# A change to a kernel

A Trainium2 kernel in Tile. Each change is traced through the code before it is run; then its result is given, and at the end why.

## The inputs

From the reference program:

~~~python
kernel_name = 'mk_adj_preln_d2_adj_256_fd6e89'
def setup_inputs(seed: int = 0):
    np.random.seed(seed)
    _w = jnp.asarray
    def _rec_inputs():
        import jax
        import jax.numpy as jnp
        _gk = jax.random.key(seed)
        x = -0.0002928 + 1 * jax.random.normal(jax.random.fold_in(_gk, 1), (16, 1024, 256), jnp.float32)
        _a = jax.random.bernoulli(jax.random.fold_in(_gk, 2), 0.0078125, (1024, 1024))
        _a = jnp.logical_or(_a, jnp.swapaxes(_a, -1, -2))
        _a = jnp.logical_or(_a, jnp.eye(1024, dtype=bool))
        _af = _a.astype(jnp.float32)
        _af = _af * jax.random.uniform(jax.random.fold_in(_gk, 3), (1024, 1024), jnp.float32, 0.05, 5.06092)
        adj = _af
        return x, adj
    x, adj = _rec_inputs()
    def _L0_gnn_setup():
        import jax, jax.numpy as jnp
        import numpy as np
        HEADS = 4
        key = jax.random.key(seed)
        k1, k2, k3 = jax.random.split(key, 3)
        B, N, C = (16, 1024, 256)
        x = jax.random.normal(k1, (B, N, C), dtype=jnp.float32)
        para = jnp.ones((1, C, 32, 32), dtype=jnp.float32)
        adj = jax.random.normal(k2, (N, N), dtype=jnp.float32)
        kv_w = jax.random.normal(k3, (C, 2 * C), dtype=jnp.float32) * 0.02
        return {'x': x, 'para': para, 'adj': adj, 'kv_w': kv_w}
    _L0_gnn_all = _L0_gnn_setup()
    _L0_gnn_in = {k: v for k, v in _L0_gnn_all.items() if k in ('para', 'kv_w', )}
    del _L0_gnn_all
    def _L1_gnn_setup():
        import jax, jax.numpy as jnp
        import numpy as np
        EPS = 1e-05
        def _batchnorm(x, gamma, beta):
            mu = jnp.mean(x, axis=0)
            var = jnp.var(x, axis=0)
            return (x - mu) * jax.lax.rsqrt(var + EPS) * gamma + beta
        key = jax.random.key(seed)
        ks = jax.random.split(key, 4)
        b, n, d, h, o = (32, 2048, 256, 512, 256)
        features = jax.random.normal(ks[0], (b, n, d), dtype=jnp.float32)
        A = jax.random.uniform(ks[1], (n, n), dtype=jnp.float32)
        lim1 = float(np.sqrt(6.0 / (d + h)))
        W1 = jax.random.uniform(ks[2], (h, d), minval=-lim1, maxval=lim1, dtype=jnp.float32)
        b1 = jnp.zeros((h,), jnp.float32)
        lim2 = float(np.sqrt(6.0 / (h + o)))
        W2 = jax.random.uniform(ks[3], (o, h), minval=-lim2, maxval=lim2, dtype=jnp.float32)
        b2 = jnp.zeros((o,), jnp.float32)
        g1 = jnp.ones((h,), jnp.float32)
        be1 = jnp.zeros((h,), jnp.float32)
        g2 = jnp.ones((o,), jnp.float32)
        be2 = jnp.zeros((o,), jnp.float32)
        return {'features': features, 'A': A, 'W1': W1, 'b1': b1, 'g1': g1, 'be1': be1, 'W2': W2, 'b2': b2, 'g2': g2, 'be2': be2}
    _L1_gnn_all = _L1_gnn_setup()
    _L1_gnn_in = {k: v for k, v in _L1_gnn_all.items() if k in ('W1', 'b1', 'g1', 'be1', 'W2', 'b2', 'g2', 'be2', )}
    del _L1_gnn_all
    return {
        "x": x,
        "adj": adj,
        "L0_gnn_para": _L0_gnn_in["para"],
        "L0_gnn_kv_w": _L0_gnn_in["kv_w"],
        "L1_gnn_W1": _L1_gnn_in["W1"],
        "L1_gnn_b1": _L1_gnn_in["b1"],
        "L1_gnn_g1": _L1_gnn_in["g1"],
        "L1_gnn_be1": _L1_gnn_in["be1"],
        "L1_gnn_W2": _L1_gnn_in["W2"],
        "L1_gnn_b2": _L1_gnn_in["b2"],
        "L1_gnn_g2": _L1_gnn_in["g2"],
        "L1_gnn_be2": _L1_gnn_in["be2"],
    }
~~~

## The kernel

This version passes the check below. Parts that the changes do not touch are left out, as marked.

~~~python
import math
from contextlib import ExitStack
import concourse.bass as bass
import concourse.tile as tile
from concourse import mybir
from concourse.bass import ts
from concourse.masks import make_identity
from concourse._compat import with_exitstack
F32 = mybir.dt.float32
AF = mybir.ActivationFunctionType
ALU = mybir.AluOpType
AX = mybir.AxisListType
PSUM = bass.MemoryType.PSUM
DRAM = bass.MemoryType.DRAM
P = 128
# ... lines 16 to 35 left out
    g2: bass.AP,
    be2: bass.AP,
    out: bass.AP,
    flag: bass.AP,
):
    nc = tc.nc
    B, N, C = x.shape
    HD = C // HEADS
    F1 = W1.shape[0]
    NC = N // P
    CC = C // P
    FC = F1 // P
    NH = N // 512
    TT = B * N // 512
    SCALE = (1.0 + 1e-06) / (math.sqrt(HD) + 1e-06)
    const = ctx.enter_context(tc.tile_pool(name="fconst", bufs=1))
# ... lines 52 to 57 stand in the diff
    make_identity(nc, ident)
    ones = const.tile([P, 32], F32, tag="ones", name="f_ones")
    nc.vector.memset(ones, 1.0)
    mhalf = const.tile([P, NC], F32, tag="mhalf", name="f_mhalf")
    nc.vector.memset(mhalf, -0.5)
    def column(src, n, name):
        t = const.tile([P, n], F32, tag=name, name=f"f_{name}")
        nc.gpsimd.dma_start(t, src.rearrange("(f p) -> p f", p=P))
        return t
    b1_t, g1_t, be1_t = column(b1, FC, "b1"), column(g1, FC, "g1"), column(be1, FC, "be1")
    b2_t, g2_t, be2_t = column(b2, CC, "b2"), column(g2, CC, "g2"), column(be2, CC, "be2")
    lasting = ctx.enter_context(tc.tile_pool(name="flasting", bufs=1))
    LASTING = ["z"] * 4 + [None] * 2 + ["w2n", "w2T"]
    st1 = const.tile([P, FC, TT, 6], F32, tag="st1", name="f_st1")
    RECS = HEADS * 512 // 32
    most = const.tile([32, RECS], F32, tag="most", name="f_most")
# ... lines 74 to 76 left out
    class BatchNorm:
# ... lines 78 to 83 left out
        def invert(self, f0, f1):
# ... lines 85 to 93 left out
            if self.offset is not None:
# ... lines 95 to 102 left out
    bn1 = BatchNorm(st1, FC, g1_t, be1_t, "bn1")
    zs = {}
    def relu_on(z, f2):
        for i in range(2):
            f = f2 + i
            nc.scalar.activation(
# ... lines 109 to 111 left out
                bias=bn1.t[:, f : f + 1],
                scale=bn1.s[:, f : f + 1],
            )
    def fetch(t, f2, z=None):
        if z is None:
            z = lasting.tile([P, 2, 512], F32, tag="z", name=f"f_z_{t}_{f2}", bufs=4)
        nc.sync.dma_start(z, z1_d[t][:, f2 : f2 + 2, :])
        return z
    def relu(t, f2):
        zs[t, f2] = fetch(t, f2)
        relu_on(zs[t, f2], f2)
    with ExitStack() as stage:
        ps_s = stage.enter_context(tc.tile_pool(name="fps_s", bufs=3, space=PSUM))
        ps_o = stage.enter_context(tc.tile_pool(name="fps_o", bufs=1, space=PSUM))
        ps_t = stage.enter_context(tc.tile_pool(name="fps_t", bufs=1, space=PSUM))
        big = stage.enter_context(tc.tile_pool(name="fbig", bufs=1))
        two = stage.enter_context(tc.tile_pool(name="ftwo", bufs=2))
        w4 = stage.enter_context(tc.tile_pool(name="fw4", bufs=5))
        pp = stage.enter_context(tc.tile_pool(name="fpp", bufs=NC))
        ow = stage.enter_context(tc.tile_pool(name="fow", bufs=1))
        small = stage.enter_context(tc.tile_pool(name="fsmall", bufs=2))
# ... lines 133 to 138 left out
        for c in range(NC):
            if LASTING[c] is None:
# ... lines 141 to 146 left out
            adj_t.append(t)
# ... lines 148 to 150 left out
        class Norm:
            def __init__(self, xt, name, sums=None):
                self.xt, self.sums = xt, sums
# ... lines 154 to 160 left out
            def stats(self, c0, c1):
                for c in range(c0, c1):
                    nc.vector.bn_stats(self.st[:, c, :], self.xt[:, c, :])
                for c in range(c0, c1):
                    nc.vector.bn_aggr(self.mv[:, c, :], self.st[:, c, :])
# ... lines 166 to 168 left out
            def relu(self, c0, c1):
                if c0 == 0:
                    nc.vector.scalar_tensor_tensor(
                        self.shift, self.mv[:, :, 0], -1.0, self.rstd, ALU.mult, ALU.mult
                    )
                    self.h = two.tile([P, NC, C], F32, tag="h", name=f"f_h_{self.name}")
                for c in range(c0, c1):
                    nc.scalar.activation(
# ... lines 177 to 179 left out
                        bias=self.shift[:, c : c + 1],
                        scale=self.rstd[:, c : c + 1],
                        accum_out=None if self.sums is None else self.sums[:, c : c + 1],
                    )
        norms, hs, sums_of, cols, rows, ws = {}, {}, {}, {}, {}, {}
        def prepare_start(b):
            sums_of[b] = small.tile([P, NC], F32, tag="sums", name=f"f_sums_{b}")
            norms[b] = Norm(xs[b], f"a{b}", sums_of[b])
            norms[b].stats(0, NC)
# ... lines 189 to 192 left out
        def prepare_row(b):
# ... lines 194 to 201 left out
            ps = ps_s.tile([P, NC, P], F32, tag="s", name=f"f_rps_{b}")
# ... lines 203 to 206 left out
            nc.scalar.copy(row, ps.rearrange("p c q -> p (c q)"))
        def weights(b, c):
            w = w4.tile([P, N], F32, tag="w4", name=f"f_w_{b}_{c}")
            nc.scalar.activation(
                w, rows[b], AF.Abs, bias=cols[b][:, c : c + 1], scale=0.5 / C
            )
            nc.scalar.activation(w, w, AF.Tanh)
            nc.vector.scalar_tensor_tensor(w, w, 1.0, adj_t[c], ALU.subtract, ALU.mult)
            ws[b, c] = w
        hTs = {}
        def turn_h(b, queue=nc.gpsimd):
            hTs[b] = []
            for d in range(CC):
                t = pp.tile([P, 4, NC, 32], F32, tag="acc", name=f"f_hQ_{b}_{d}", bufs=2)
# ... lines 221 to 224 left out
                to = pp.tile([P, N], F32, tag="p", name=f"f_hT_{b}_{d}")
# ... lines 226 to 231 left out
                hTs[b].append(to)
        def graph(b, between):
            gps = [ps_s.tile([P, N], F32, tag="s", name=f"f_gps_{b}_{d}") for d in range(CC)]
            hT = None
            para_t = []
            for c in range(NC):
                for step in between.get(c, ()):
                    step()
                if c == 5:
                    for d in range(CC):
                        t = w4.tile([P, N], F32, tag="w4", name=f"f_para_{b}_{d}")
                        nc.sync.dma_start(t, para_v[:, d, :])
                        para_t.append(t)
                w = ws.pop((b, c))
                for d in range(CC):
                    for g in range(NH):
# ... lines 248 to 256 left out
            for step in between.get(NC, ()):
# ... lines 258 to 261 left out
            for d in range(CC):
                ps = ps_s.tile([P, N], F32, tag="s", name=f"f_kps_{b}_{d}")
                for g in range(NH):
# ... lines 265 to 272 left out
                nc.scalar.copy(kT[:, d, :], ps)
                nc.vector.tensor_mul(qT[:, d, :], gps[d], para_t[d])
                nc.scalar.activation(qT[:, d, :], qT[:, d, :], AF.Relu, scale=-SCALE)
            for c4 in range(0, NC, 4):
                ps = ps_s.tile([P, 4, C], F32, tag="s", name=f"f_vps_{b}_{c4}")
# ... lines 278 to 286 left out
                nc.scalar.copy(v[:, c4 : c4 + 4, :], ps)
            return qT, kT, v
        def attention(b, qT, kT, v, hooks):
            steps = [(g, pair) for g in range(NH) for pair in range(HEADS // 2)]
            p_of, acc_of, oT_of, o_of, red_of = {}, {}, {}, {}, {}
            def scores(s, within=None):
                g, pair = steps[s]
                for m in range(NC):
                    ps = ps_s.tile([P, 2, 512], F32, tag="s", name=f"f_s_{b}_{s}_{m}")
# ... lines 296 to 304 left out
                    p = pp.tile([P, 2, 512], F32, tag="p", name=f"f_p_{b}_{s}_{m}")
                    nc.scalar.activation(p, ps, AF.Exp)
                    p_of[s, m] = p
                    if m == 1:
                        acc = pp.tile(
                            [P, 2, 512], F32, tag="acc", name=f"f_acc_{b}_{s}", bufs=2
                        )
                        nc.vector.tensor_add(acc, p_of[s, 0], p)
                        acc_of[s] = acc
# ... lines 314 to 317 left out
            def partial(s):
                g, pair = steps[s]
                t = ow.tile([P, 2, 16, 32], F32, tag="sums", name=f"f_sums_{b}_{s}")
# ... lines 321 to 328 left out
                nc.vector.tensor_reduce(red_of[g][:, pair], t, AX.X, ALU.add)
            def values(s):
                g, pair = steps[s]
                o_of[s] = ps_o.tile([P, 512], F32, tag="o", name=f"f_o_{b}_{s}")
# ... lines 333 to 342 left out
                if pair == 0:
                    oT_of[g] = ow.tile(
                        [P, HEADS // 2, 4, 4, 32], F32, tag="oT", name=f"f_oT_{b}_{g}", bufs=2
# ... lines 346 to 350 left out
            def finish(g):
                kept = {}
                def collect():
                    t = ow.tile([32, RECS, 4], F32, tag="parts", name=f"f_parts_{b}_{g}")
                    red = red_of.pop(g).rearrange("p h e j -> p (h e j)")
                    for a in range(4):
                        nc.scalar.copy(t[:, :, a], red[ts(a, 32), :])
                    kept["parts"] = t
                def invert():
                    t = small.tile([32, HEADS // 2, 2, 16], F32, tag="rec", name=f"f_rec_{b}_{g}")
                    every = t.rearrange("p h e j -> p (h e j)")
                    nc.vector.tensor_reduce(every, kept["parts"], AX.X, ALU.add)
# ... lines 363 to 365 left out
                    kept["rec"] = t
                def spread():
                    t = small.tile([P, HEADS // 2, 4, 4], F32, tag="recs", name=f"f_recs_{b}_{g}")
                    for a in range(4):
                        nc.scalar.copy(
                            t[ts(a, 32)].rearrange("p h j c -> p h c j"),
                            kept["rec"][:, :, a // 2].rearrange("p h (c j) -> p h c j", c=4),
                        )
                    kept["recs"] = t
                def scale():
                    oT = oT_of.pop(g)
                    blocks = oT.rearrange("p h j c i -> p (h j c) i")
                    nc.vector.tensor_mul(
                        blocks,
                        blocks,
                        kept["recs"]
# ... lines 382 to 385 left out
                    t = ow.tile(
                        [P, HEADS // 2, 4, 4, 32], F32, tag="att", name=f"f_att_{b}_{g}"
                    )
                    for a in range(4):
                        for j in range(4):
                            nc.sync.dma_start(
                                t[ts(j, 32), :, a].rearrange("r h c i -> r h (c i)"),
                                oT[ts(a, 32), :, j].rearrange("r h c i -> r h (c i)"),
                            )
                    kept["att"] = t
                def add():
                    here = xr[b][:, 4 * g : 4 * g + 4, :].rearrange("p c (h i) -> p c h i", i=32)
                    nc.vector.tensor_add(
                        here, here, kept["att"].rearrange("p h a c i -> p c (h a) i")
                    )
                return [collect, invert, spread, scale, add]
            first = finish(0)
            collect, invert, spread, scale, add = first
# ... lines 404 to 414 left out
            return [add] + finish(1)
        KH = NC // 2
        def block(k, j):
            return ahatT[:, KH * k : KH * (k + 1), ts(j, 512)]
        def third_tiles(b, k):
            return [
                pp.tile([P, 2, 512], F32, tag="p", name=f"f_t{k}_{b}_{i}") for i in range(KH // 2)
# ... lines 422 to 434 left out
                    nc.sync.dma_start(t_d[k][:, 2 * i : 2 * i + 2, :], made[k][i])
            return made
        def load_thirds(b):
            made = [third_tiles(b, k) for k in range(3)]
            for k in range(3):
                for i in range(KH // 2):
                    nc.sync.dma_start(made[k][i], t_d[k][:, 2 * i : 2 * i + 2, :])
            return made
        def linear1(b, h1, thirds, between):
            def a(i, k):
                return h1[:, KH * k : KH * (k + 1), ts(i, P)]
            def pair_of_sums(n):
                return pp.tile([P, 2, KH, P], F32, tag="acc", name=f"f_hs{n}_{b}", bufs=2)
            s12, s34 = pair_of_sums(1), pair_of_sums(3)
            s1, s2, s3, s4 = s12[:, 0], s12[:, 1], s34[:, 0], s34[:, 1]
            nc.vector.tensor_add(s1, a(1, 0), a(1, 1))
# ... lines 451 to 464 stand in the diff
            def resident(k, j):
                return lambda m: block(k, j)[:, m, :]
            def third(k):
                return lambda m: thirds[k][m // 2][:, m % 2, :]
            if b + 2 == B:
                spare = big.tile([P, 4, 512], F32, tag="v", name="f_u")
            else:
                spare = [
                    t[:, i]
                    for t in (
                        ow.tile([P, 2, 512], F32, tag="oT", name=f"f_u{n}_{b}", bufs=2)
                        for n in range(2)
                    )
                    for i in range(2)
                ]
            def kept(n):
                return spare[:, n] if b + 2 == B else spare[n]
# ... lines 482 to 515 stand in the diff
                ps = ps_s.tile([P, 2, 512], F32, tag="s", name=f"f_zps_{t}_{f2}")
                z = w4.tile([P, 2, 512], F32, tag="w4", name=f"f_z1_{t}_{f2}")
                for i in range(2):
                    f = f2 + i
                    for d in range(CC):
                        nc.tensor.matmul(
                            ps[:, i, :],
                            w1T[:, d, ts(f, P)],
                            aggT[:, d, :],
                            start=(d == 0),
                            stop=(d == CC - 1),
# ... lines 527 to 547 stand in the diff
                for g in range(NH):
                    linear1_out(b, g, agg[g], [0])
                bn1.invert(0, 2)
                bn1.affine(0, 2)
                linear1_out(b, 0, agg[0], [2])
                relu_on(zs[0, 0], 0)
# ... lines 554 to 560 stand in the diff
            xr[b] = load_x(b)
        def arrive(b):
            if b < B:
                xs[b] = load_x(b)
        ahatT = big.tile([P, NC, N], F32, tag="ahatT", name="f_ahatT")
        ROW = P // NC
        def columns(i):
            view = ahatT.rearrange("p m (i q) -> p m i q", i=NC)
            return view[:, :, :, ROW * i : ROW * (i + 1)]
        def as_columns(nodes):
            return nodes.rearrange("p (q i) -> p i q", i=NC)
        deg = small.tile([P, NC], F32, tag="deg", name="f_deg", bufs=1)
        rsum = small.tile([P, NC], F32, tag="rsum", name="f_rsum", bufs=1)
        diag = small.tile([P, NC], F32, tag="diag", name="f_diag", bufs=1)
        dinv = small.tile([P, NC], F32, tag="dinv", name="f_dinv", bufs=1)
        drow = []
        def turn_adj(i, copy):
            ps = ps_s.tile([P, NC, P], F32, tag="s", name=f"f_adjps_{i}")
            for m in range(NC):
                nc.tensor.transpose(ps[:, m, :], adj_t[i][:, ts(m, P)], ident)
            copy(columns(i), ps.rearrange("p m (q i) -> p m i q", i=NC))
        def unused(name):
            return pp.tile([P, N], F32, tag="p", name=f"f_unused_{name}")
# ... lines 584 to 591 left out
        def diagonal():
# ... lines 593 to 597 left out
            nc.vector.tensor_reduce(diag, on, AX.X, ALU.add)
# ... lines 599 to 602 left out
        def roots_row():
            t = pp.tile([P, N], F32, tag="p", name="f_drow")
            ps = ps_s.tile([P, NC, P], F32, tag="s", name="f_drowps")
            for c in range(NC):
                nc.tensor.transpose(ps[:, c, :], dinv[:, c : c + 1].to_broadcast([P, P]), ident)
            nc.scalar.copy(
# ... lines 609 to 611 left out
            drow.append(t)
        def scale_adj(m):
            nc.vector.scalar_tensor_tensor(
                ahatT[:, m, :], ahatT[:, m, :], dinv[:, m : m + 1], drow[0], ALU.mult, ALU.mult
            )
        def turned(src, n, k, name):
            ps = ps_s.tile([P, k, n, P], F32, tag="s", name=f"f_{name}ps")
# ... lines 619 to 622 left out
        with tc.manual_schedule(engines={ENG.PE, ENG.Activation, ENG.DVE, ENG.Pool, ENG.SP}):
            prepare_start(0)
            for i in range(2):
                turn_adj(i, nc.scalar.copy)
# ... lines 627 to 629 left out
                turn_adj(i, nc.vector.tensor_copy)
            prepare_row(0)
            weights(0, 0)
            for i in range(4, 6):
                turn_adj(i, nc.vector.tensor_copy)
            weights(0, 1)
            w1n = w4.tile([P, FC, C], F32, tag="w4", name="f_w1n")
            nc.sync.dma_start(w1n, W1.rearrange("(f p) d -> p f d", p=P))
            w1T = big.tile([P, CC, F1], F32, tag="w1T", name="f_w1T")
            def turn_w1():
                nc.scalar.copy(w1T.rearrange("p d f -> p (d f)"), turned(w1n, FC, CC, "w1"))
            qkv = graph(
                0,
                {
                    0: [lambda: weights(0, 2), lambda: turn_h(0, nc.sync)],
                    1: [lambda: weights(0, 3), lambda: turn_adj(6, nc.scalar.copy)],
# ... lines 646 to 652 stand in the diff
            )
            prepare_row(1)
            diagonal()
            for b in range(B):
                hooks = {}
                if b + 1 < B:
                    for c in range(2):
                        hooks.setdefault(c, []).append(lambda c=c: weights(b + 1, c))
                    if b == 0:
                        for m in range(NC):
                            hooks.setdefault(m // 2, []).append(lambda m=m: column_sums(m))
                        hooks[3].append(roots)
                else:
                    w2n = lasting.tile([P, CC, F1], F32, tag="w2n", name="f_w2n")
                    nc.sync.dma_start(w2n, W2.rearrange("(c p) f -> p c f", p=P))
                left = attention(b, *qkv, hooks)
                def more(c):
                    return lambda: weights(b + 1, c)
                norm = Norm(xr[b], f"b{b}")
                between = {
                    0: [
                        lambda: turn_h(b + 1), more(2), left[0], left[1], left[2], more(3),
                        left[3], left[4], more(4),
                    ],
                    1: [more(5)],
                    2: [more(6), lambda: norm.stats(0, 4)],
                    3: [more(7)],
                    4: [left[5], lambda: norm.stats(4, NC), norm.invert],
# ... lines 681 to 684 left out
                if b == 0:
                    scale = [lambda m=m: scale_adj(m) for m in range(NC)]
                    between[3].insert(0, roots_row)
                    between[4] = scale[:3] + between[4] + [scale[3]]
                if b + 1 < B:
                    if 0 < b < B - 2:
                        thirds = load_thirds(b)
                    qkv = graph(b + 1, between)
                    if b == 0:
                        for step in scale[4:]:
                            step()
                        thirds = make_thirds(b)
                if b + 2 < B:
                    linear1_all(
                        b,
                        norm.h,
                        thirds,
# ... lines 702 to 705 left out
                elif b + 1 < B:
                    kept_h = norm.h
                    again(b + 1)
                else:
                    w2T = lasting.tile([P, FC, C], F32, tag="w2T", name="f_w2T")
                    def first():
                        norm.stats(0, 4)
                        left[3]()
                        left[4]()
                    def second():
                        pass
                    def third():
                        left[5]()
                        norm.stats(4, NC)
                        norm.invert()
                        nc.scalar.copy(
                            w2T.rearrange("p f c -> p (f c)"), turned(w2n, CC, FC, "w2")
                        )
                        norm.relu(0, NC)
                        leave(b)
                    for step in left[:3]:
                        step()
                    thirds = load_thirds(b)
                    def nothing():
                        pass
                    linear1_all(b - 1, kept_h, thirds, first, second, third)
                    linear1_all(b, norm.h, thirds, nothing, nothing, nothing)
    with ExitStack() as stage:
        big = stage.enter_context(tc.tile_pool(name="fbig2", bufs=1))
        io = stage.enter_context(tc.tile_pool(name="fio", bufs=NH * (AHEAD - 2)))
        xts = {}
        def load_x1(b, pool=None, tag="x1", bufs=None):
            xts[b] = []
            for h in range(NH):
                t = (pool or io).tile([P, NC // NH, C], F32, tag=tag, name=f"f_x1t_{b}_{h}", bufs=bufs)
                nc.sync.dma_start(t, x1_d[b].rearrange("(p h i) d -> p h i d", h=NH, p=P)[:, h])
                xts[b].append(t)
        st2 = big.tile([P, CC, TT, 6], F32, tag="st2", name="f_st2")
        with tc.manual_schedule(engines={ENG.PE, ENG.Activation, ENG.DVE, ENG.Pool, ENG.SP}):
            bn1.affine(FC - 2, FC)
            z2 = big.tile([P, CC, B - 1, N], F32, tag="z2", name="f_z2")
# ... lines 747 to 750 left out
            def product(ps, t, c, f2):
                for f in range(f2, f2 + 2):
                    nc.tensor.matmul(
                        ps,
                        w2T[:, f, ts(c, P)],
                        zs[t, f2][:, f - f2, :],
                        start=(f == 0),
                        stop=(f == FC - 1),
                    )
            def place(t, c):
                b, g = divmod(t, NH)
                return z2[:, c, b, ts(g, 512)]
            def stats(t, c):
                nc.vector.bn_stats(st2[:, c, t, :], place(t, c))
            sums = lasting.tile([P, 4, 2, P], F32, tag="w2n", name="f_w2s")
            a = lambda i, k: w2T[:, 2 * k : 2 * k + 2, ts(i, P)]
            def weight_sums():
                nc.vector.tensor_add(sums[:, 0], a(1, 0), a(1, 1))
                nc.vector.tensor_sub(sums[:, 1], sums[:, 0], a(0, 0))
                nc.vector.tensor_sub(sums[:, 2], a(0, 0), a(1, 0))
                nc.vector.tensor_sub(sums[:, 3], a(0, 1), sums[:, 1])
            class Pair:
# ... lines 773 to 776 left out
                def load(self):
                    p = self.p
                    t0, t1 = self.t
                    def new(name):
                        return io.tile([P, 2, 512], F32, tag="x1", name=f"f_z{name}_{p}")
                    self.t2, self.t3 = new("t2"), new("t3")
                    self.b[0, 0] = fetch(t0, 0, new("b11"))
                    self.b[1, 0] = fetch(t0, 2)
                    self.b[0, 1] = fetch(t1, 0, new("b12"))
                    self.b[1, 1] = fetch(t1, 2, new("b22"))
                    self.t4 = new("t4")
                def relu(self, k, j):
                    relu_on(self.b[k, j], 2 * k)
                def sums13(self):
                    nc.vector.tensor_sub(self.t3, self.b[1, 1], self.b[0, 1])
                    nc.vector.tensor_sub(self.b[0, 1], self.b[0, 1], self.b[0, 0])
                    self.t1 = self.b[0, 1]
                def sums24(self):
                    nc.vector.tensor_sub(self.t2, self.b[1, 1], self.t1)
                    nc.vector.tensor_sub(self.t4, self.b[1, 0], self.t2)
                def mult(self, ps, left, right, start=False):
                    for m in range(2):
                        nc.tensor.matmul(
                            ps,
                            left[:, m, :],
                            right[:, m, :],
                            start=start and m == 0,
                            stop=(m == 1),
                            skip_group_check=not start,
                        )
                def keep(self, j, c):
                    nc.scalar.copy(place(self.t[j], c), self.x)
                def add(self, j, c, ps):
                    nc.vector.tensor_add(place(self.t[j], c), place(self.t[j], c), ps)
                def m1(self):
                    self.x = bank(f"f_zx_{self.p}")
                    self.mult(self.x, a(0, 0), self.b[0, 0], True)
                def m2(self):
                    ps = bank(f"f_zm2_{self.p}")
                    self.mult(ps, a(0, 1), self.b[1, 0], True)
                    self.add(0, 0, ps)
                def m6(self):
                    self.mult(self.x, sums[:, 1], self.t2)
                def m7(self):
                    self.m = bank(f"f_zm7_{self.p}")
                    self.mult(self.m, sums[:, 2], self.t3, True)
                def m5(self):
                    self.mult(self.x, sums[:, 0], self.t1)
                def m3(self):
                    self.mult(self.x, sums[:, 3], self.b[1, 1])
                def m4(self):
                    self.mult(self.m, a(1, 1), self.t4)
                def out(self, j):
                    self.add(j, 1, self.m)
# ... lines 831 to 843 left out
            def plain(t, ps, f2):
                for c in range(CC):
                    product(ps[c], t, c, f2)
            def plain_out(t, ps):
                for c in range(CC):
                    nc.vector.tensor_copy(place(t, c), ps[c])
                    stats(t, c)
            SEVEN = range(1, B - 3)
            rest = range(2 * SEVEN[-1] + 2, TT - 2)
            def fetch_all(t):
                for f2 in range(0, FC, 2):
                    z = io.tile([P, 2, 512], F32, tag="x1", name=f"f_zz_{t}_{f2}")
                    zs[t, f2] = fetch(t, f2, z)
            def relu_all(t):
                for f2 in range(0, FC, 2):
                    relu_on(zs[t, f2], f2)
# ... lines 860 to 868 left out
            first = pairs[SEVEN[0]]
            first.load()
            for k, j in ((0, 0), (0, 1), (1, 1), (1, 0)):
                first.relu(k, j)
            pairs[SEVEN[1]].load()
            first.sums13()
            first.sums24()
            for t in range(2):
                plain_out(t, begun[t])
            first.m1()
            first.keep(0, 0)
            for p in SEVEN:
# ... lines 881 to 883 left out
                now.m2()
                stats(now.t[0], 0)
# ... lines 886 to 888 left out
                now.m6()
                now.keep(0, 1)
                now.m7()
# ... lines 892 to 894 left out
                now.m5()
                now.keep(1, 1)
                if soon:
                    soon.sums13()
                    soon.m1()
                    soon.keep(0, 0)
                else:
                    for t in rest:
                        fetch_all(t)
                    for t in range(TT - 2, TT):
                        for f2 in range(0, FC, 2):
                            zs[t, f2] = fetch(t, f2)
# ... lines 907 to 912 left out
                now.m3()
# ... lines 914 to 916 left out
                now.m4()
                now.out(0)
                for t, c in ((now.t[1], 1), (now.t[1], 0), (now.t[0], 1)):
                    stats(t, c)
# ... lines 921 to 936 left out
            last = {}
            for t in range(TT - 2, TT):
                relu_all(t)
            for c in range(CC):
                for t in range(TT - 2, TT):
                    ps = ps_last.tile([P, 512], F32, tag="last", name=f"f_z2ps_{t}_{c}")
                    product(ps, t, c, 0)
                    product(ps, t, c, 2)
                    nc.vector.bn_stats(st2[:, c, t, :], ps)
                    last[t % 2, c] = ps
# ... lines 947 to 951 left out
            def finish(b, c, i0, i1):
                s, t = bn2.s[:, c : c + 1], bn2.t[:, c : c + 1]
                def scaled(out, src):
                    if c == 0:
                        nc.scalar.activation(out, src, AF.Identity, bias=t, scale=s)
                    else:
                        nc.vector.tensor_scalar(out, src, s, t, ALU.mult, ALU.add)
                if b + 1 < B:
# ... lines 960 to 962 left out
                else:
# ... lines 964 to 966 left out
                    for g in range(NH):
                        scaled(ready[b, c][:, ts(g, 512)], last[g, c])
            for b in range(B):
# ... lines 970 to 972 left out
                for i0 in range(0, NC, 4):
# ... lines 974 to 981 left out
                    outs.append(ps)
                if b + 1 < B:
# ... lines 984 to 989 left out
                if b + AHEAD < B:
# ... lines 991 to 1032 left out
):
    nc = tc.nc
    B, N, C = x.shape
# ... lines 1036 to 1039 left out
    FC = F1 // P
    NH = N // 512
    TT = B * N // 512
    SCALE = (1.0 + 1e-06) / (math.sqrt(HD) + 1e-06)
    const = ctx.enter_context(tc.tile_pool(name="const", bufs=1))
    dram = ctx.enter_context(tc.tile_pool(name="dram", bufs=1, space=DRAM))
    ps_s = ctx.enter_context(tc.tile_pool(name="ps_s", bufs=2, space=PSUM))
    ps_t = ctx.enter_context(tc.tile_pool(name="ps_t", bufs=2, space=PSUM))
    ps_o = ctx.enter_context(tc.tile_pool(name="ps_o", bufs=2, space=PSUM))
    x1_d = [dram.tile([P, NC, C], F32, tag=f"x1_{b}", name=f"x1_{b}") for b in range(B)]
    z1_d = [dram.tile([P, FC, 512], F32, tag=f"z1_{t}", name=f"z1_{t}") for t in range(TT)]
# ... lines 1051 to 1060 left out
    b1_t, g1_t, be1_t = column(b1, FC, "b1"), column(g1, FC, "g1"), column(be1, FC, "be1")
    b2_t, g2_t, be2_t = column(b2, CC, "b2"), column(g2, CC, "g2"), column(be2, CC, "be2")
    st1 = const.tile([P, FC, TT, 6], F32, tag="st1", name="st1")
# ... lines 1064 to 1078 left out
    with ExitStack() as stage:
        big = stage.enter_context(tc.tile_pool(name="big", bufs=1))
        two = stage.enter_context(tc.tile_pool(name="two", bufs=2))
        w4 = stage.enter_context(tc.tile_pool(name="w4", bufs=3))
        pp = stage.enter_context(tc.tile_pool(name="pp", bufs=8))
        ptp = stage.enter_context(tc.tile_pool(name="ptp", bufs=3))
        small = stage.enter_context(tc.tile_pool(name="small", bufs=3))
# ... lines 1086 to 1097 left out
        w1n = w4.tile([P, FC, C], F32, tag="w4", name="w1n")
        nc.sync.dma_start(w1n, W1.rearrange("(f p) d -> p f d", p=P))
        w1T = big.tile([P, CC, F1], F32, tag="w1T", name="w1T")
        for d in range(CC):
            ps = ps_t.tile([P, FC, P], F32, tag="t", name=f"w1ps_{d}")
            for f in range(FC):
                nc.tensor.transpose(ps[:, f, :], w1n[:, f, ts(d, P)], ident)
            nc.vector.tensor_copy(w1T[:, d, :], ps.rearrange("p f q -> p (f q)"))
        def layernorm_relu(xt, name, sums=None):
            st = small.tile([P, NC, 6], F32, tag="ln_st", name=f"st_{name}")
            mv = small.tile([P, NC, 2], F32, tag="ln_mv", name=f"mv_{name}")
            for c in range(NC):
                nc.vector.bn_stats(st[:, c, :], xt[:, c, :])
# ... lines 1111 to 1117 left out
            nc.vector.scalar_tensor_tensor(shift, mv[:, :, 0], -1.0, rstd, ALU.mult, ALU.mult)
            h = two.tile([P, NC, C], F32, tag="h", name=f"h_{name}")
            for c in range(NC):
                nc.scalar.activation(
# ... lines 1122 to 1124 left out
                    bias=shift[:, c : c + 1],
                    scale=rstd[:, c : c + 1],
                    accum_out=None if sums is None else sums[:, c : c + 1],
                )
            return h
        def prepare(b, xt):
            sums = small.tile([P, NC], F32, tag="sums", name=f"sums_{b}")
            h = layernorm_relu(xt, f"a{b}", sums)
            col = small.tile([P, NC], F32, tag="col", name=f"col_{b}")
            nc.vector.tensor_scalar_mul(col, sums, -0.5 / C)
            hT = big.tile([P, CC, N], F32, tag="hT", name=f"hT_{b}")
            for d in range(CC):
                for g in range(NH):
                    ps = ps_t.tile([P, 4, P], F32, tag="t", name=f"hps_{b}_{d}_{g}")
# ... lines 1139 to 1142 left out
            for g in range(NH):
                ps = ps_t.tile([P, 512], F32, tag="t", name=f"rps_{b}_{g}")
# ... lines 1145 to 1148 left out
                nc.scalar.copy(row[:, ts(g, 512)], ps)
            return h, hT, row, col
        def graph(b, h, hT, row, col):
            gps = [ps_s.tile([P, N], F32, tag="s", name=f"gps_{b}_{d}") for d in range(CC)]
            for c in range(NC):
                w = w4.tile([P, N], F32, tag="w4", name=f"w_{b}_{c}")
# ... lines 1155 to 1199 left out
        def scores(b, pair, quarter, j, qT, kT, group):
            c = 2 * quarter + j
            for e in range(2):
# ... lines 1203 to 1217 left out
                nc.scalar.activation(
# ... lines 1219 to 1221 left out
                    bias=group["nmax"][:, i : i + 1],
# ... lines 1223 to 1255 left out
        def add_to_x(group, xt):
            b, pair, quarter = group["id"]
            oT = ptp.tile([P, 2 * P], F32, tag="oT", name=f"oT_{b}_{pair}_{quarter}", bufs=2)
# ... lines 1259 to 1275 left out
        def linear1(b, h1):
            for g in range(NH):
                aggT = w4.tile([P, CC, 512], F32, tag="w4", name=f"aggT_{b}_{g}")
                for d in range(CC):
                    ps = ps_t.tile([P, 512], F32, tag="t", name=f"aps_{b}_{g}_{d}")
                    for m in range(NC):
                        nc.tensor.matmul(
                            ps,
                            h1[:, m, ts(d, P)],
                            ahatT[:, m, ts(g, 512)],
                            start=(m == 0),
                            stop=(m == NC - 1),
                        )
                    nc.vector.tensor_copy(aggT[:, d, :], ps)
                t = NH * b + g
                for f2 in range(0, FC, 2):
                    z = w4.tile([P, 2, 512], F32, tag="w4", name=f"z1_{t}_{f2}")
                    for i in range(2):
                        f = f2 + i
                        ps = ps_t.tile([P, 512], F32, tag="t", name=f"zps_{t}_{f}")
                        for d in range(CC):
                            nc.tensor.matmul(
                                ps,
                                w1T[:, d, ts(f, P)],
                                aggT[:, d, :],
                                start=(d == 0),
                                stop=(d == CC - 1),
                            )
                        nc.scalar.activation(z[:, i, :], ps, AF.Identity, bias=b1_t[:, f : f + 1])
                        nc.vector.bn_stats(st1[:, f, t, :], z[:, i, :])
                    nc.gpsimd.dma_start(z1_d[t][:, f2 : f2 + 2, :], z)
# ... lines 1307 to 1321 left out
            on = small.tile([P, P], F32, tag="on", name=f"on_{m}", bufs=1)
# ... lines 1323 to 1328 left out
        drow = w4.tile([P, N], F32, tag="w4", name="drow")
# ... lines 1330 to 1333 left out
                on = small.tile([P, P], F32, tag="on", name=f"on2_{c}", bufs=1)
# ... lines 1335 to 1341 left out
        h1 = None
        for b in range(B):
# ... lines 1344 to 1351 left out
            for n, (pair, quarter) in enumerate(todo):
                group = {
                    "id": (b, pair, quarter),
                    "nmax": small.tile([P, 4], F32, tag="nmax", name=f"nmax_{b}_{n}"),
                    "sums": small.tile([P, 4], F32, tag="psum", name=f"psum_{b}_{n}"),
# ... lines 1357 to 1372 left out
            h1 = layernorm_relu(xt, f"b{b}")
        linear1(B - 1, h1)
    with ExitStack() as stage:
        big = stage.enter_context(tc.tile_pool(name="big2", bufs=1))
# ... lines 1377 to 1380 left out
        for f2 in range(0, FC, 2):
# ... lines 1382 to 1390 left out
        s1, t1 = batchnorm_affine(st1, FC, g1_t, be1_t, "bn1")
# ... lines 1392 to 1407 left out
        s2, t2 = batchnorm_affine(st2, CC, g2_t, be2_t, "bn2")
        for t in range(TT):
# ... lines 1410 to 1412 left out
            for c in range(CC):
                nc.scalar.activation(
# ... lines 1415 to 1417 left out
                    bias=t2[:, c : c + 1],
# ... lines 1419 to 1433 left out
def kernel(**inputs):
# ... lines 1435 to 1441 left out
    for name in _INS:
        a = _np.ascontiguousarray(inputs[name])
        arrays[f"in_{name}_dram"] = a
        args.append(nc.dram_tensor(f"in_{name}_dram", a.shape, _mybir.dt.from_np(a.dtype), kind="ExternalInput").ap())
    for i, (shape, dtype) in enumerate(_OUTS):
        dt = _mybir.dt.from_np(_np.dtype(dtype))
        args.append(nc.dram_tensor(f"out_{i}_dram", shape, dt, kind="ExternalOutput").ap())
# ... lines 1449 to 1453 left out
~~~

## The check

Each version is built for the chip and then run in the instruction-level simulator with its race detector on. The run must end, and the outputs must be finite and agree with the reference within bounds. A version can fail by a data race, a semaphore race, a deadlock, NaN or inf, wrong values, a read of memory that it has not written, or a refusal by the build. The simulator fills memory that was never written with NaN and refuses most reads of bytes that still belong to an earlier tile. Tile gives a tile its slot at its first write; tiles of one tag take their slots in the order in which the code first writes them, while other ready work may be reordered; a deadlock over slots is found when the kernel is built.

## Change 1, to the kernel above

~~~diff
--- before.py
+++ after.py
@@ -52,6 +52,7 @@
     dram = ctx.enter_context(tc.tile_pool(name="fdram", bufs=1, space=DRAM))
     x1_d = [dram.tile([N, C], F32, tag=f"fx1_{b}", name=f"fx1_{b}") for b in range(B)]
     row_d = [dram.tile([N], F32, tag=f"frow_{b}", name=f"frow_{b}") for b in range(B)]
+    w1s_d = dram.tile([P, 4, FC * P // 2], F32, tag="fw1s", name="fw1s")
     t_d = [dram.tile([P, 4, 512], F32, tag=f"ft_{k}", name=f"ft_{k}") for k in range(3)]
     z1_d = [dram.tile([P, FC, 512], F32, tag=f"fz1_{t}", name=f"fz1_{t}") for t in range(TT)]
     ident = const.tile([P, P], F32, tag="ident", name="f_ident")
@@ -451,14 +452,15 @@
             nc.vector.tensor_sub(s2, s1, a(0, 0))
             nc.vector.tensor_sub(s3, a(0, 0), a(1, 0))
             nc.vector.tensor_sub(s4, a(0, 1), s2)
-            def product(ps, left, right):
+            def product(ps, left, right, more=False):
                 for m in range(KH):
                     nc.tensor.matmul(
                         ps,
                         left[:, m, :],
                         right(m),
-                        start=(m == 0),
+                        start=not more and m == 0,
                         stop=(m == KH - 1),
+                        skip_group_check=more,
                     )
             def new(n):
                 return ps_s.tile([P, 512], F32, tag="s", name=f"f_aps{n}_{b}")
@@ -482,34 +484,120 @@
             agg = [
                 w4.tile([P, CC, 512], F32, tag="w4", name=f"f_aggT_{b}_{g}") for g in range(NH)
             ]
-            m1 = new(1)
-            product(m1, a(0, 0), resident(0, 0))
-            u1 = kept(1)
-            nc.scalar.copy(u1, m1)
-            m2 = new(2)
-            product(m2, a(0, 1), resident(1, 0))
-            nc.vector.tensor_add(agg[0][:, 0, :], u1, m2)
-            m6 = new(6)
-            product(m6, s2, third(0))
-            u2 = kept(2)
-            nc.vector.tensor_add(u2, u1, m6)
+            ps, sum_ps = new(2), new(1)
+            product(sum_ps, a(0, 0), resident(0, 0))
+            u1, u2, u3 = kept(1), kept(2), kept(3)
+            nc.scalar.copy(u1, sum_ps)
+            product(ps, a(0, 1), resident(1, 0))
+            nc.vector.tensor_add(agg[0][:, 0, :], u1, ps)
+            product(sum_ps, s2, third(0), True)
+            nc.scalar.copy(u2, sum_ps)
             between[0]()
             m7 = new(7)
             product(m7, s3, third(1))
-            u3 = kept(3)
-            nc.vector.tensor_add(u3, u2, m7)
+            nc.vector.tensor_add(u2, u2, m7)
             between[1]()
-            m5 = new(5)
-            product(m5, s1, resident(0, 1))
-            nc.vector.tensor_add(agg[1][:, 1, :], u3, m5)
-            nc.vector.tensor_add(u2, u2, m5)
+            product(sum_ps, s1, resident(0, 1), True)
+            nc.scalar.copy(u3, sum_ps)
+            nc.vector.tensor_add(agg[1][:, 1, :], u3, m7)
             m4 = new(4)
             product(m4, a(1, 1), third(2))
-            nc.vector.tensor_sub(agg[0][:, 1, :], u3, m4)
-            m3 = new(3)
-            product(m3, s4, resident(1, 1))
-            nc.vector.tensor_add(agg[1][:, 0, :], u2, m3)
-            between[2](agg)
+            nc.vector.tensor_sub(agg[0][:, 1, :], u2, m4)
+            product(sum_ps, s4, resident(1, 1), True)
+            nc.scalar.copy(agg[1][:, 0, :], sum_ps)
+            between[2](agg, spare[:, 0:2] if b + 2 == B else None)
+        FH = FC // 2
+        def w1_part(i, k):
+            return w1T[:, k, ts(i, FH * P)]
+        def make_w1_sums():
+            t = pp.tile([P, 4, FH * P], F32, tag="p", name="f_w1s")
+            s1, s2, s3, s4 = (t[:, n, :] for n in range(4))
+            nc.vector.tensor_add(s1, w1_part(1, 0), w1_part(1, 1))
+            nc.vector.tensor_sub(s2, s1, w1_part(0, 0))
+            nc.vector.tensor_sub(s3, w1_part(0, 0), w1_part(1, 0))
+            nc.vector.tensor_sub(s4, w1_part(0, 1), s2)
+            nc.sync.dma_start(w1s_d, t)
+        def load_w1_sums(b):
+            t = pp.tile([P, 4, FH * P], F32, tag="p", name=f"f_w1s_{b}")
+            nc.sync.dma_start(t, w1s_d)
+            return t
+        def linear1_seven(b, agg, sums, up, middle):
+            t23, t4 = (
+                pp.tile([P, 2, 512], F32, tag="p", name=f"f_zt{n}_{b}") for n in (23, 4)
+            )
+            t2, t3, t4 = t23[:, 0], t23[:, 1], t4[:, 0]
+            part = lambda k, j: agg[j][:, k, :]
+            nc.vector.tensor_sub(t3, part(1, 1), part(0, 1))
+            nc.vector.tensor_sub(part(0, 1), part(0, 1), part(0, 0))
+            t1 = part(0, 1)
+            nc.vector.tensor_sub(t2, part(1, 1), t1)
+            nc.vector.tensor_sub(t4, part(1, 0), t2)
+            def mult(ps, left, right, more=False):
+                for i in range(FH):
+                    nc.tensor.matmul(
+                        ps[i],
+                        left[:, ts(i, P)],
+                        right,
+                        start=not more,
+                        stop=True,
+                        skip_group_check=more,
+                    )
+            def new(n):
+                return ps_s.tile([P, FH, 512], F32, tag="s", name=f"f_zps{n}_{b}")
+            def both(ps):
+                return [ps[:, i, :] for i in range(FH)]
+            c = {
+                (i, j): w4.tile([P, FH, 512], F32, tag="w4", name=f"f_z1_{b}_{i}{j}")
+                for i, j in ((0, 0), (1, 0), (1, 1), (0, 1))
+            }
+            def biased(i, j, ps):
+                for n in range(FH):
+                    f = FH * i + n
+                    nc.scalar.activation(
+                        c[i, j][:, n, :], ps[:, n, :], AF.Identity, bias=b1_t[:, f : f + 1]
+                    )
+            def add_biased(i, j, ps):
+                for n in range(FH):
+                    f = FH * i + n
+                    nc.vector.scalar_tensor_tensor(
+                        c[i, j][:, n, :], ps[n], b1_t[:, f : f + 1], up[:, n, :], ALU.add, ALU.add
+                    )
+            def store(i, j):
+                nc.sync.dma_start(z1_d[NH * b + j][:, FH * i : FH * (i + 1), :], c[i, j])
+            def stats(i, j):
+                for n in range(FH):
+                    nc.vector.bn_stats(st1[:, FH * i + n, NH * b + j, :], c[i, j][:, n, :])
+            m2, sum_ps = new(2), new(1)
+            mult(both(sum_ps), w1_part(0, 0), part(0, 0))
+            biased(0, 0, sum_ps)
+            mult(both(m2), w1_part(0, 1), part(1, 0))
+            nc.vector.tensor_add(c[0, 0], c[0, 0], m2)
+            store(0, 0)
+            stats(0, 0)
+            m7 = new(7)
+            mult(both(m7), sums[:, 2], t3)
+            mult(both(sum_ps), sums[:, 1], t2, True)
+            biased(1, 0, sum_ps)
+            middle()
+            m4 = new(4)
+            mult(both(m4), w1_part(1, 1), t4)
+            nc.vector.tensor_add(c[1, 0], c[1, 0], m7)
+            nc.vector.tensor_add(c[1, 0], c[1, 0], m4)
+            store(1, 0)
+            mult(both(sum_ps), sums[:, 0], t1, True)
+            nc.scalar.copy(up, sum_ps)
+            stats(1, 0)
+            add_biased(1, 1, both(m7))
+            store(1, 1)
+            m3 = [
+                ps_t.tile([P, 512], F32, tag="t", name=f"f_zps3a_{b}"),
+                ps_o.tile([P, 512], F32, tag="o", name=f"f_zps3b_{b}"),
+            ]
+            mult(m3, sums[:, 3], part(1, 1))
+            add_biased(0, 1, m3)
+            store(0, 1)
+            stats(1, 1)
+            stats(0, 1)
         def linear1_out(b, g, aggT, parts=range(0, FC, 2)):
             t = NH * b + g
             for f2 in parts:
@@ -527,21 +615,23 @@
                         )
                 for i in range(2):
                     f = f2 + i
-                    if g + 1 == NH and f2 + 2 == FC and b + 1 < B:
-                        nc.vector.tensor_scalar_add(z[:, i, :], ps[:, i, :], b1_t[:, f : f + 1])
-                    else:
-                        nc.scalar.activation(
-                            z[:, i, :], ps[:, i, :], AF.Identity, bias=b1_t[:, f : f + 1]
-                        )
+                    nc.scalar.activation(
+                        z[:, i, :], ps[:, i, :], AF.Identity, bias=b1_t[:, f : f + 1]
+                    )
                 for i in range(2):
                     nc.vector.bn_stats(st1[:, f2 + i, t, :], z[:, i, :])
                 nc.sync.dma_start(z1_d[t][:, f2 : f2 + 2, :], z)
         def linear1_all(b, h1, thirds, early, late, last):
-            def second(agg):
-                linear1_out(b, 0, agg[0])
-                last()
-                linear1_out(b, 1, agg[1])
-            def very_last(agg):
+            sums = []
+            def first():
+                early()
+                if b + 1 < B:
+                    sums.append(load_w1_sums(b))
+            def second(agg, up):
+                if up is None:
+                    up = ow.tile([P, 2, 512], F32, tag="oT", name=f"f_u4_{b}", bufs=2)
+                linear1_seven(b, agg, sums[0], up, last)
+            def very_last(agg, up):
                 for f2 in range(0, FC, 2):
                     for t in range(2):
                         zs[t, f2] = fetch(t, f2)
@@ -554,7 +644,7 @@
                 linear1_out(b, 1, agg[1], [2])
                 bn1.invert(2, 4)
                 relu_on(zs[1, 0], 0)
-            linear1(b, h1, thirds, [early, late, second if b + 1 < B else very_last])
+            linear1(b, h1, thirds, [first, late, second if b + 1 < B else very_last])
         def leave(b):
             nc.sync.dma_start(x1_d[b].rearrange("(c p) d -> p c d", p=P), xr[b])
         def again(b):
@@ -646,7 +736,7 @@
                     2: [turn_w1, lambda: weights(0, 4), lambda: prepare_start(1)],
                     3: [lambda: weights(0, 5), lambda: turn_adj(7, nc.scalar.copy)],
                     4: [lambda: weights(0, 6), lambda: prepare_end(1), lambda: again(0)],
-                    5: [lambda: weights(0, 7)],
+                    5: [lambda: weights(0, 7), make_w1_sums],
                     7: [lambda m=m: row_sums(m) for m in range(4)],
                     8: [lambda m=m: row_sums(m) for m in range(4, NC)],
                 },
~~~

### Trace

1. The hunks in order.
   - `w1s_d` is a new DRAM tile, [128, 4, 256] (FC = 4), with its own tag.
   - `product` gains `more`, which drops `start` and skips the group check.
   - `linear1` keeps one PSUM tile `sum_ps` (pool `ps_s`, tag "s") through M1, M6, M5 and M3. `kept(1..3)` are reused and `between[2]` gets a second argument.
   - `make_w1_sums` and `load_w1_sums` each take one `pp` tile of tag "p".
   - `linear1_seven` takes two `pp` tiles of tag "p" (`t23`, `t4`), four `w4` tiles, PSUM tiles of tag "s", and one tile each from `ps_t` and `ps_o`.
   - `linear1_out` always adds the bias on ScalarE.
   - `linear1_all` gains `first`, `second(agg, up)` and a possible third "oT" tile.
   - The hook of graph 0 at c = 5 gains `make_w1_sums`.

2. `w1s_d`: FC * P // 2 = 256 and FH * P = 256, so the shapes match `t`. It is written by `nc.sync.dma_start(w1s_d, t)` in graph 0 at c = 5. `turn_w1` fills `w1T` at c = 2, before that. All loads come later and depend on the write through the DRAM tile. Closed.

3. `product(..., more=True)`: does the later sum land on M1? The first matmul of M1 has start=True and clears the bits of its bank. The Trainium skill's PSUM page says that a matmul without `first_mm` adds where the bit is set, and that ScalarE and VectorE accesses do not change the bits. An "s" slot is [P, N] F32 = 4 KiB = two banks, and no other tile shares it while `sum_ps` lives. Every write of `sum_ps` covers the same 512 columns. The intermediate read by `nc.scalar.copy(u1, sum_ps)` is ordered against M6 by the tile's dependencies. Closed.

4. Algebra of `linear1`: u1 = M1 and agg[0][0] = M1 + M2. u2 = M1 + M6, then + M7. u3 = M1 + M6 + M5 and agg[1][1] = u3 + M7. agg[0][1] = u2 - M4. The last copy gives M1 + M6 + M5 + M3. All four equal the removed expressions.

5. Algebra of `linear1_seven`: t3 = B22 - B12, t1 = B12 - B11, t2 = B22 - t1, t4 = B21 - t2.
   - c[0,0] = M1 + b + M2.
   - c[1,0] = M1 + M6 + b + M7 + M4, where the plus sign is right because t4 is B21 - t2.
   - c[1,1] = up + M7 + b with up = M1 + M6 + M5.
   - c[0,1] = up + M3 + b.

   The sums index 0..3 as s1..s4, and the uses `sums[:, 2]`, `[:, 1]`, `[:, 0]`, `[:, 3]` agree. t3 is taken before `part(0, 1)` is overwritten. Each `mult` half writes its own bank, so start=True on i = 1 does not clear i = 0. The values hold.

6. PSUM slots of tag "s" (three). In `linear1_seven`, `sum_ps` and `m2` are live, then `m7`. `m2` is read by `tensor_add(c[0, 0], ...)` before `middle()`. During `middle()`, `sum_ps` and `m7` are held and one slot turns over. At b = 14 `middle` is `third`, whose `turned` takes one slot and evacuates it at once. `m4` then takes the same slot. M3 uses `ps_t` and `ps_o`, one bank per half. With 3·2 + 1 + 1 = 8 banks it fits. The hooks for the earlier b are left out. Closed for the printed ones.

7. `w4` (five slots): agg[0] and agg[1], then c[0,0], c[1,0], c[1,1], c[0,1], six in all. The last reads of agg[0] are `t4` and M2, before the fourth c tile is written. agg[1] plus four c tiles is five, and c[0,0] is also stored early. It fits.

8. "oT" (two slots): `f_u0` holds u1 and `f_u1` holds u2 and u3. u1's last read is the add into agg[0][:, 0, :], so `f_u4` can take `f_u0`'s slot when `nc.scalar.copy(up, sum_ps)` writes it. At b = 14 `up` is `spare[:, 0:2]`, which overlaps u1 inside one tile. That write follows u1's read by tracked dependency. Closed.

9. Tag "p" of `pp`, bufs = NC = 1024 / 128 = 8. `third_tiles` makes KH // 2 = 2 tiles per k, so 6 tiles for k = 0..2. Question: do the new "p" tiles fit beside them?
   - Middle trip, b = 5: thirds hold 6 slots, and graph(6) has finished with its two hT tiles by then. In `linear1`, M6 reads `third(0)`, `first` loads `f_w1s_5` (7 slots), then M7 and M4 read the other thirds. These thirds belong to this b alone (`if 0 < b < B - 2: thirds = load_thirds(b)`), so they can be released by the time `linear1_seven` writes `t23` and `t4`. It fits.
   - Trip b = 0: the tiles come from `make_thirds(0)` and are also used only once. It fits the same way.

10. The last trip, b = B - 1 = 15. The code calls `thirds = load_thirds(b)` once, then `linear1_all(b - 1, kept_h, thirds, first, second, third)` and `linear1_all(b, norm.h, thirds, nothing, nothing, nothing)`. The six tiles are read again by M6, M7 and M4 of the second call, so none can be released during the first. The slot count in the first call (argument b = 14):
    - thirds: 6 slots, all held until the second call.
    - `f_w1s_14`: `b + 1 < B` is 15 < 16, so `sums.append(load_w1_sums(b))` runs, 7 slots.
    - `f_zt23_14`: first written by `nc.vector.tensor_sub(t3, part(1, 1), part(0, 1))`, 8 slots.
    - `f_zt4_14`: first written by `nc.vector.tensor_sub(t4, part(1, 0), t2)`, a ninth.

11. Can one of the eight be released before the write of `t4`?
    - `t23` cannot, since the write of `t4` itself reads t2, which is `t23[:, 0]`.
    - `f_w1s_14` cannot. Its last read is `mult(m3, sums[:, 3], part(1, 1))`, which stands on PE after `mult(both(m4), w1_part(1, 1), t4)`. The block is under `tc.manual_schedule` with PE and DVE in it, so code order holds on PE and that M4 needs `t4`.
    - The thirds cannot. Their last readers are PE matmuls of linear1(15), behind the same M4, and M6 and M7 of that call also need `h1` sums that stand later on DVE than the blocked subtraction.

    Every release waits for the instruction that asks for the slot. This is a cycle over slots, independent of timing.

12. Could `acc` slots or a size give the room? `acc` is another tag with bufs=2. `t4` uses only half its tile, but it is a separate tile of tag "p" and still takes a whole slot. The removed code placed only the six thirds here and left two slots free, while three are now wanted.

13. Remaining places: the bias change in `linear1_out` is the same arithmetic on ScalarE reading PSUM, which is legal. `very_last(agg, up)` ignores `up`, and `linear1` passes `None` for b = 15. `make_w1_sums` at c = 5 needs one "p" slot and releases it after its DMA. The other holders there are the two hT tiles.

14. Weighing: the arithmetic, PSUM bits, `w4`, "oT" and DRAM traffic close. The pool `pp` does not close at linear1(14): nine live tiles of tag "p" in eight slots, with the ninth's writer needed for every release. The build should report a deadlock over slots before any value is computed.

Verdict before the run: it deadlocks (chance of passing: 4 in 100).

### Result

The version deadlocked.

~~~text
DeadlockException: Deadlock detected!
Tile f_zt4_14_11269 (needed by I-11273, InstTensorTensor from kernel.py::534) is waiting for a slot of tag 'p' of pool 'fpp' (bufs=8); all of that tag's slots are held by f_t0_15_0_11174, f_t0_15_1_11175, f_t1_15_0_11176, f_t1_15_1_11177, f_t2_15_0_11178, f_t2_15_1_11179, f_w1s_14_11243, f_zt23_14_11268.
Tile f_w2ps_11308 (needed by I-11309, InstMatmult from kernel.py::711) is waiting for a slot of tag 's' of pool 'fps_s' (bufs=3); all of that tag's slots are held by f_zps1_14_11279, f_zps2_14_11278, f_zps7_14_11290.
If the tiles on a line above must be live at the same time, raise bufs= for their tag or give some of them another tag.
  line 1539, in kernel: with _tile.TileContext(nc) as tc:
~~~

## Trying a fix

Steps 10 and 11 found it: `f_zt4_14` is the ninth tile of tag "p" beside six `f_t*_15` thirds, `f_w1s_14` and `f_zt23_14`. The `f_w2ps` line follows, since `f_zps2_14` awaits a later DVE add. Tag "acc" has room once `linear1` is done.

~~~diff
--- before.py
+++ after.py
@@ -523,7 +523,6 @@
             return t
         def linear1_seven(b, agg, sums, up, middle):
-            t23, t4 = (
-                pp.tile([P, 2, 512], F32, tag="p", name=f"f_zt{n}_{b}") for n in (23, 4)
-            )
+            t23 = pp.tile([P, 2, 512], F32, tag="p", name=f"f_zt23_{b}")
+            t4 = pp.tile([P, 2, 512], F32, tag="acc", name=f"f_zt4_{b}", bufs=2)
             t2, t3, t4 = t23[:, 0], t23[:, 1], t4[:, 0]
             part = lambda k, j: agg[j][:, k, :]
~~~

Tag "p" then holds exactly eight tiles at b = 14. The "acc" slots belong to `s12` and `s34`, whose last reader, M3 of `linear1`, needs nothing from `linear1_seven`; `t4` leaves its slot after M4, before the next pair of sums. The slot size stays 4 KiB, so space does not grow. Left-out hooks in `middle` could use "acc", and a value or PSUM fault hidden by the build failure could show. Both seem unlikely. Chance of passing: 86 in 100.

The patched version passed the check.

The run confirms that `t4` under tag "acc" lets the slots of the last trip turn over, and that no further fault showed behind the build failure; the patched version was not run on a chip. The patch cures the fault and keeps the whole change. It gives up an "acc" slot from the write of `t4` until M4. The forecast left the hooks passed as `middle` open; the check passed with them in place.

## Why change 1 failed

The rule that decides the case is that, when all slots of a tag are held, a new tile of that tag can be written only if the last use of some holder can finish without the new tile. It comes from Tile's slots and the code order under `tc.manual_schedule`. Before the change, the first call of the last trip took nothing from tag "p" beyond the thirds, which left two slots free.

The "acc" slots meet the rule: `s12` is last read by `product(sum_ps, s1, resident(0, 1), True)`, before `t4` is written.

On a chip. The build stops while the instructions are being ordered, so no program exists and nothing reaches a chip.

The trace in hindsight. Steps 10 and 11 decided it, and the count and the order of releases that they give hold. Step 12's count also holds: two slots were free beside the thirds and three were wanted. Its remark that `acc` is another tag closed that tag as room for a tile of tag "p"; moving the tile itself to "acc" was the way out. Step 6 rested partly on left-out hooks. The patched version keeps the algebra, the `more=True` accumulation and the use of "w4" and "oT", so its pass supports what steps 3 to 8 closed, as far as the simulator's check reaches.

To carry over. When a change adds scratch tiles to a shared tag inside a helper, count that tag's live tiles at every call of the helper, above all where earlier tiles are kept for a second call, as in the last trip here. Where the count passes bufs, check that the last use of some holder can finish without the new tile.
